# A change to a kernel

A Trainium2 kernel in raw Bass. Each change is traced through the code before it is run; then its result is given, and at the end why.

## The inputs

From the reference program:

~~~python
kernel_name = 'mk_conv_attn_hybrid_d2_conv_nhwc768_r2_c5be90'
~~~

The reference program's inputs, by name, type and shape:

~~~text
x: float32 [4, 32, 32, 384]
L0_conv_in_proj_w: float32 [384, 384]
L0_conv_conv_w: float32 [192, 1, 3, 3]
L0_conv_conv_b: float32 [192]
L0_conv_x_proj_w: float32 [4, 56, 192]
L0_conv_dt_projs_w: float32 [4, 192, 24]
L0_conv_dt_projs_b: float32 [4, 192]
L0_conv_A_logs: float32 [768, 16]
L0_conv_Ds: float32 [768]
L0_conv_out_norm_g: float32 [192]
L0_conv_out_norm_b: float32 [192]
L0_conv_out_proj_w: float32 [384, 192]
L1_attn_w_qkv: float32 [384, 1152]
L1_attn_b_qkv: float32 [1152]
L1_attn_w_proj: float32 [384, 384]
L1_attn_b_proj: float32 [384]
L1_ffn_router_w: float32 [384, 8]
L1_ffn_w1: float32 [8, 384, 1536]
L1_ffn_b1: float32 [8, 1536]
L1_ffn_w2: float32 [8, 1536, 384]
L1_ffn_b2: float32 [8, 384]
~~~

## The kernel

This version passes the check below. Parts that the changes do not touch are left out, as marked.

~~~python
from contextlib import ExitStack
import concourse.bass as bass
from concourse import mybir
ALU = mybir.AluOpType
ACT = mybir.ActivationFunctionType
AX = mybir.AxisListType
F32 = mybir.dt.float32
BF16 = mybir.dt.bfloat16
U32 = mybir.dt.uint32
B, HW, C, DI, N, R, K = 4, 32, 384, 192, 16, 24, 4
S = HW * HW
T = B * S
P = 128
CT = C // P
H2 = P // 2
J = DI // H2
NP = B // 2
NQ = NP * 2 * J
OJ = 2 * J
PART = 3
DR = 2 * R
SR = 2 * N
BR = PART * SR
UN = 2 * N
HALF = S // 2
DELTA_AT = (8, 9, 11, 12)
POOL_AT = 12
# ... lines 28 to 34 stand in the diff
TB = S // P
NH = 12
HD = C // NH
# ... lines 38 to 40 left out
CPT = CAP // P
# ... lines 42 to 44 left out
CW = C + 2
TURN_AT = 1
class Count:
    def __init__(self, eng, sem):
        self.eng, self.sem, self.base, self.n, self.loop, self.per = eng, sem, 0, 0, None, 0
    def enter(self, i, per):
        self.base, self.n, self.loop, self.per = self.base + self.n, 0, i, per
# ... lines 52 to 54 left out
    def step(self, ins):
        ins.then_inc(self.sem, 1)
        self.n += 1
        v = self.base + self.n
# ... lines 59 to 64 stand in the diff
    def take(self, *dims, dtype=F32, rows=P):
        n = 1
        for d in dims:
            n *= d
        cols = n // 2 if dtype == BF16 else n
        assert self.at + cols <= self.end, (self.at, cols, self.end)
        v = self.arena[0:rows, self.at:self.at + cols]
        self.at += cols
        if dtype != F32:
            v = v.bitcast(dtype)
        if len(dims) > 1:
            names = [f"d{i}" for i in range(len(dims))]
            v = v.rearrange(f"p ({' '.join(names)}) -> p {' '.join(names)}", **dict(zip(names[1:], dims[1:])))
        return v
def hybrid_block_kernel(nc, a, out):
# ... lines 80 to 85 stand in the diff
        COLS = 53200
# ... lines 87 to 93 stand in the diff
        a_neg = always.take(OJ, 2, N)
        dt_bias = always.take(OJ, 2, 1)
        d_sum = always.take(OJ, 1)
        d_two = always.take(2, OJ)
        conv_b, norm_g, norm_b = always.take(J), always.take(J), always.take(J)
        b1_col, bq_col = always.take(E, MT), always.take(CT)
        sel_lhs = always.take(N, P, dtype=BF16)
# ... lines 101 to 107 stand in the diff
        w_in, conv_w = ra.take(CT, 2, J, P), ra.take(J, TAPS)
        gn_sel, gn_back = ra.take(CT, GRP), ra.take(CT, P)
        bst, mv, chan = ra.take(2, CT, 2, 6), ra.take(2, CT, 2), ra.take(2, CT, 2)
        gst, gaff, caff = ra.take(2, 4), ra.take(2, 2), ra.take(2, CT, 2)
        rw = Region(arena, BCD, COLS - CPT * CW)
        z_sb, xpad, conv_diag = rw.take(J, S), rw.take(J, PADW, PADW), rw.take(J, PE_TAPS, P)
        tap_sum = rw.take(2, S)
# ... lines 115 to 125 stand in the diff
        r4 = Region(arena, R4, COLS - CPT * CW)
        w_out, mean_w = r4.take(J, C), r4.take(P)
        z4, yt, ysq, yg, rst4 = r4.take(J, HALF), r4.take(J, HALF), r4.take(J, HALF), r4.take(J, HALF), r4.take(HALF)
        x2 = Region(arena, XY - NT * CW, XY).take(NT, CW)
        r5 = Region(arena, R4 + CT * M, COLS)
        xn5, xnT = r5.take(2, C + 1), r5.take(CT, S)
# ... lines 132 to 146 left out
        tstat, trstd, tbst, tmv = rg.take(NT, 2), rg.take(NT, 1), rg.take(4, 6), rg.take(4, 2)
# ... lines 148 to 157 left out
        to_row, from_row = r6.take(2, CPT, dtype=U32), r6.take(2, CPT, dtype=U32)
        g_slot = r6.take(2, CPT)
        ps = ctx.enter_context(nc.psum_tensor("ps", [P, 8, 512], F32))
        def pair_of_banks(b):
            return ps[:, b:b + 2, :].rearrange("p b c -> p (b c)")
# ... lines 163 to 168 stand in the diff
        pool_set, dve_c, act_c = sem("pool_set"), sem("dve_chain"), sem("act_chain")
        a_cut, a_exp, setup = sem("a_clamped"), sem("a_exp"), sem("dve_setup")
        chan_ok, grp_ok, gaff_ok, caff_ok, xn_ok = (sem(n) for n in ("channel_stats", "group_sums", "group_affine", "channel_affine", "xn_ready"))
# ... lines 172 to 178 stand in the diff
        b_ok, c_ok, c_free, dec_ok = (sem(n) for n in ("b_spread", "c_spread", "c_copied", "decay_ready"))
        p1_ok, sc_ok, p2_ok, ya_ok, yev_ok = (sem(n) for n in ("input_ready", "scanned", "readout_ready", "y_added", "y_evacuated"))
        ld4, ld_t, ld_z, yt_ok, mean_ok, yc_ok, sq_ok, var_ok, yn_ok, af_ok, yg_ok, op_ok, ta_ok = (sem(n) for n in (
            "ld_w4", "ld_tokens", "ld_z", "yt_ready", "mean_filled", "centred", "squared", "var_filled", "normed",
            "affine_done", "gated", "outproj_filled", "tokens_added"))
        ld5, xn5_ok, tp_ok, tpc_ok, gr_ok, gc_ok, xk_ok, xkc_ok, vk_ok, bd_ok, m_ok, mc_ok, we_ok, wec_ok, bro_ok = (sem(n) for n in (
            "ld_w5", "tokens_normed", "turned", "turned_copied", "gram_added", "gram_copied", "xk_filled", "xk_copied", "vk_added", "vk_masked",
            "m_filled", "m_copied", "weff_filled", "weff_copied", "bias_row"))
        at_ok, ta2_ok, x2_ok, t2_ok, t2c_ok, lg_ok, lgc_ok = (sem(n) for n in (
            "attn_filled", "attn_added", "x2_ready", "x2_turned", "x2_turned_copied", "logits_filled", "logits_copied"))
        x2s_ok = sem("x2_stored")
        passed = sem("passed")
        gvar_ok, gstd_ok, std_ok = sem("group_var"), sem("group_std"), sem("std_ready")
        tvar_ok, tstd_ok = sem("token_var"), sem("token_std")
        shift_ok, rexp_ok, hot_ok, cum_ok, idx_ok = (sem(n) for n in ("logits_shifted", "router_exp", "one_hot", "cumsum_filled", "slots_ready"))
        zero_st, scat, ld_w, ld_xe, ld_b2 = sem("zeros_stored"), sem("scattered"), [sem("ld_set0"), sem("ld_set1")], sem("ld_slots"), sem("ld_b2")
        xt_ok, xtc_ok, h_ok, hg_ok, o_ok, ob_ok, og_ok, yo_st = (sem(n) for n in (
            "slots_turned", "slots_turned_copied", "h_filled", "h_gelu", "o_filled", "o_biased", "o_gelu", "rows_scattered"))
        meta_ok, res_ld, fin_ok = sem("slot_owner"), sem("residuals_in"), sem("final_ready")
        tok_st, out_st = sem("tokens_kept"), sem("tokens_out")
        CONSTS = [
            (ident, "ident"), (ones, "ones"), (a_neg, "a_logs"), (dt_bias, "dt_bias"), (d_two, "ds"),
# ... lines 201 to 205 left out
        PLACED = 16 * 2 * PART
        block = ctx.enter_context(nc.Block())
        def settled(eng):
# ... lines 209 to 215 stand in the diff
            for dst, name in CONSTS:
                sp.dma_start(dst, a[name]).then_inc(ld_c, 16)
            sp.wait_ge(pool_set, 4)
            for e in range(E):
                sp.dma_start(slot_in[e * CAP:(e + 1) * CAP].rearrange("(p i) c -> p (i c)", i=CPT), blank.rearrange("p i c -> p (i c)")).then_inc(zero_st, 16)
            def store_z(p):
                for r in range(2):
                    sp.wait_ge(ev_free, 3 + p * 9 + (3 * r + 3))
                    lo = H2 * (1 - r)
                    sp.dma_start(z_dram[p, H2 * r:H2 * r + H2], z_sb[lo:lo + H2]).then_inc(z_st[r], 16)
            with nc.sync.Fori(0, NP - 1) as p:
                store_z(p)
                sp.wait_ge(ip_ok, 1 + p * 9 + 6)
# ... lines 229 to 242 stand in the diff
                sp.wait_ge(z_st[r], 1 + 16 * NP)
            sp.dma_start(w_out, a["w_out"]).then_inc(ld4, 16)
            sp.dma_start(mean_w, a["mean_w"]).then_inc(ld4, 16)
            sp.dma_start(z4, z_dram[0, :, :, 0:HALF]).then_inc(ld_z, 16)
            sp.dma_start(tok, a["x_tok"]).then_inc(ld_t, 16)
            sp.wait_ge(zero_st, 16 * E)
            for dst, name in ((w_kv, "w_kv"), (w_qT, "w_qT"), (w_p, "w_p"), (bkv, "b_kv"), (head_mask, "head_mask"),
                              (rt_w, "router_w"), (bproj[0:1], "b_proj"), (rank8, "rank"), (tri, "tri")):
                sp.dma_start(dst, a[name]).then_inc(ld5, 16)
# ... lines 252 to 258 stand in the diff
            out_v, tok_v = out.rearrange("(i p) c -> p i c", p=P), tok_dram.rearrange("(i p) c -> p i c", p=P)
            for b in range(B):
                sp.wait_ge(ta2_ok, 1 + b * TB + TB)
                rows_b = tok[:, b * TB:(b + 1) * TB]
# ... lines 263 to 266 left out
            sp.wait_ge(scat, 16 * NT)
            slot_in_v = slot_in.rearrange("(e i p) c -> e p i c", i=CPT, p=P)
            sp.dma_start(xe, slot_in_v[0]).then_inc(ld_xe, 16)
            sp.dma_start(b2_bc, a["b2"].rearrange("e c -> (e c)").partition_broadcast(P)).then_inc(ld_b2, 16)
# ... lines 271 to 285 left out
            sp.wait_ge(yo_st, 16 * NT)
        @block.gpsimd
        def _(pool):
# ... lines 289 to 292 left out
            nc.gpsimd.iota(token, [[P, NT]], base=0, channel_multiplier=1).then_inc(token_ok, 1)
            pool.sem_inc(p2_ok, RING)
            pool.sem_inc(x2s_ok, 2)
            with nc.gpsimd.Fori(0, NP) as p:
                for j in range(J):
                    pool.wait_ge(ev_free, 3 + p * 9 + (6 + j + 1))
                    nc.gpsimd.tensor_copy(xy[:, p * OJ + (J + j), :].rearrange("p (w h) -> p w h", h=HW),
                                          xy[:, p * OJ + j, :].rearrange("p (h w) -> p w h", w=HW)).then_inc(xT_ok, 1)
# ... lines 301 to 317 stand in the diff
            with nc.gpsimd.Fori(0, B) as b:
                for i in range(TB):
# ... lines 320 to 323 left out
            pool.wait_ge(x2s_ok, 2 + NT)
            for i in range(NT):
                pool.indirect_dma_start(out=slot_in, out_offset=bass.IndirectOffsetOnAxis(ap=slot_s[:, i:i + 1], axis=0),
# ... lines 327 to 348 left out
        def _(act):
            chain = Count(act, act_c)
            act.sem_inc(ev_free, 3)
            act.sem_inc(dts_ok, 2)
            act.sem_inc(c_free, 1)
            act.sem_inc(tpc_ok, 2)
            for s in (t2c_ok, lgc_ok, og_ok):
                act.sem_inc(s, 1)
            act.wait_ge(ld_c, LD_C)
            act.wait_ge(a_cut, 1)
            nc.scalar.activation(a_neg, a_neg, ACT.Exp).then_inc(a_exp, 1)
            act.wait_ge(pool_set, 4)
            with nc.scalar.Fori(0, NP) as p:
                for r in range(2):
                    act.wait_ge(gvar_ok, p * 2 + (r + 1))
                    nc.scalar.activation(gaff[0:GRP, r, 0:1], gst[0:GRP, r, 3:4], ACT.Sqrt, bias=eps_col[0:GRP]).then_inc(gstd_ok, 1)
                    act.wait_ge(z_st[r], 1 + p * 16)
                    for j in range(J):
                        n = 3 * r + j
                        lo, zlo = H2 * r, H2 * (1 - r)
                        act.wait_ge(ip_ok, 1 + p * 9 + (n + 1))
                        nc.scalar.activation(xpad[lo:lo + H2, j, 1:1 + HW, 1:1 + HW],
                                             SLOT3[n % 3][lo:lo + H2].rearrange("p (h w) -> p h w", w=HW),
                                             ACT.Copy).then_inc(xh_ok, 1)
                        nc.scalar.activation(z_sb[zlo:zlo + H2, j], SLOT3[n % 3][zlo:zlo + H2], ACT.Silu).then_inc(ev_free, 1)
                for j in range(J):
                    act.wait_ge(conv_ok, p * J + (2 + j + 1))
                    settled(act)
                    nc.scalar.activation(xy[:, p * OJ + j, :], SLOT3[j], ACT.Silu, bias=conv_b[:, j:j + 1]).then_inc(ev_free, 1)
            def delta_weights(q, dr):
                nc.scalar.activation(wdt_cur[0:DR, dr], dt_w[0:DR, q % OJ, dr, :], ACT.Copy).then_inc(wdt_ok, 1)
            delta_weights(0, 0)
            with nc.scalar.Fori(0, NP) as p:
                for k in range(K):
                    o, dr = k % 2, k // 2
# ... lines 384 to 389 stand in the diff
            u_made = [None]
            def delta_parts(q, dr, step):
                jq = q * 2 + dr
                bias = dt_bias[:, q % OJ, dr, :]
                if step == 0:
# ... lines 395 to 397 left out
                    settled(act)
                    nc.scalar.activation(dlt[:, dr], C_PS, ACT.Identity, bias=bias).then_inc(dtev_ok, 1)
# ... lines 400 to 402 left out
                elif step == 2:
                    act.wait_ge(act_c, u_made[0])
                    nc.scalar.activation(dux[:, dr], t_abs, ACT.Exp, scale=-1.0).then_inc(u_ok, 1)
# ... lines 406 to 408 left out
            def units(q, first, last):
                for u in range(UN):
                    dr, n = divmod(u, N)
# ... lines 412 to 421 stand in the diff
                    act.wait_ge(c_ok, U + 1)
                    act.wait_ge(p2_ok, U + 1)
                    nc.scalar.activation(c_sb[:, u % RING], C_PS, ACT.Copy).then_inc(c_free, 1)
                    if not (last and dr):
# ... lines 426 to 430 left out
            for r in range(2):
                act.wait_ge(z_st[r], 1 + 16 * NP)
# ... lines 433 to 440 stand in the diff
            with nc.scalar.Fori(1, NQ - 1) as q:
                chain.enter(q - 1, PER)
                units(q, False, False)
            chain.leave(NQ - 2)
            units(NQ - 1, False, True)
            with nc.scalar.Fori(0, 2 * NP) as c:
# ... lines 447 to 457 left out
            nc.scalar.activation(trstd.rearrange("p i s -> p (i s)"), tstat[:, :, 1], ACT.Sqrt, bias=eps_col).then_inc(tstd_ok, 1)
            def turned(b, i):
                act.wait_ge(tp_ok, b * TB + (2 + i + 1))
                act.wait_ge(at_ok, 1 + b * TB)
                nc.scalar.activation(xnT[:, :, i * P:(i + 1) * P],
                                     ps[:, i % 2, 0:C].rearrange("p (t c) -> p t c", t=CT), ACT.Copy).then_inc(tpc_ok, 1)
            def x2_turned(b, i, bank):
                act.wait_ge(t2_ok, b * TB + (i + 2))
                act.wait_ge(lg_ok, b * TB + (i + 1))
                nc.scalar.activation(x2T[:, i % 2], ps[:, bank, 0:C].rearrange("p (t c) -> p t c", t=CT),
                                     ACT.Copy).then_inc(t2c_ok, 1)
            def logits_out(b):
                act.wait_ge(lg_ok, b * TB + (2 + TB))
                settled(act)
                nc.scalar.activation(logit[:, bass.ts(b, TB), :], ps[:, 7, C:C + TB * E].rearrange("p (i e) -> p i e", e=E),
                                     ACT.Copy).then_inc(lgc_ok, 1)
            def image(b, first):
# ... lines 475 to 483 left out
                for t in range(CT):
                    act.wait_ge(m_ok, b * CT + (t + 1))
                    ins = nc.scalar.activation(m_sb[:, t], ps[:, 2 + t, 0:C], ACT.Copy)
                ins.then_inc(mc_ok, 1)
                for cb, bank in enumerate((5, 0, 1)):
                    act.wait_ge(we_ok, b * (CT + 1) + (cb + 2))
                    ins = nc.scalar.activation(w_eff[:, cb], ps[:, bank, 0:C], ACT.Copy)
# ... lines 491 to 502 left out
            nc.scalar.activation(logit, logit, ACT.Exp).then_inc(rexp_ok, 1)
            act.wait_ge(idx_ok, 1)
            def slots_turned(e, s):
                for t in range(CT):
                    act.wait_ge(xt_ok, e * CT + (t + 1))
                    nc.scalar.activation(xeT[:, s, t], ps[:, t, :], ACT.Copy).then_inc(xtc_ok, 1)
            def expert(e, s, first, last):
# ... lines 510 to 518 left out
                for i in range(CPT):
                    act.wait_ge(ob_ok, 1 + e * CPT + (i + 1))
                    nc.scalar.activation(yo[:, i], y_pre[:, i % 2], ACT.Gelu_apprx_tanh).then_inc(og_ok, 1)
                    if i == TURN_AT and not last:
# ... lines 523 to 526 left out
            with nc.scalar.Fori(1, E // 2 - 1) as g:
                for s in range(2):
                    expert(g * 2 + s, s, False, False)
            expert(E - 2, 0, False, False)
# ... lines 531 to 537 stand in the diff
            for s in (ip_ok, var_ok, at_ok, op_ok):
                pe.sem_inc(s, 1)
            pe.wait_ge(ld_c, LD_C)
            pe.wait_ge(setup, 1)
            with nc.tensor.Fori(0, NP) as p:
# ... lines 543 to 571 left out
            pe.wait_ge(ev_free, 3 + 9 * NP)
            pe.wait_ge(xT_ok, J * NP)
            with nc.tensor.Fori(0, NP) as p:
                for k in range(K):
                    o = k % 2
                    pe.wait_ge(split_ok, p * (2 * K) + (2 * k + 1))
                    pe.wait_ge(dts_ok, p * K + (k + 1))
                    for h in range(2):
                        for j in range(J):
                            mm = pe.matmul(SLOT3[k % 2][:, h * 512:(h + 1) * 512], xproj_w[:, k, j],
                                           xy[:, p * OJ + (o * J + j), h * 512:(h + 1) * 512],
                                           start=(j == 0), stop=(j == J - 1))
                    mm.then_inc(xp_ok, 1)
            def spread(q, u, m, dst):
# ... lines 586 to 592 stand in the diff
                for h in range(2):
                    mm = pe.matmul(C_PS[:, h * 512:(h + 1) * 512], wdt_cur[0:DR, dr],
                                   dts[0:DR, q // J, dr, h * 512:(h + 1) * 512], start=True, stop=True)
                mm.then_inc(dt_ok, 1)
            def add_y(q, u):
                if u == 0 and not (isinstance(q, int) and q == 0):
# ... lines 599 to 605 stand in the diff
                if u >= LAG:
                    add_y(q, u - LAG)
# ... lines 608 to 618 stand in the diff
                        pe.wait_ge(dtev_ok, q * 2 + (dr + 2))
                    pe.wait_ge(c_free, U + 1)
                    spread(q, u, 1, C_PS).then_inc(c_ok, 1)
                    if not after_dt:
                        add_trailing_y(q, u, first)
                    if n == DT_AT and not (last and dr):
                        pe.wait_ge(c_free, U + 2)
                        delta_product(q + dr, 1 - dr)
            pe.wait_ge(dts_ok, 2 + 1)
# ... lines 628 to 635 stand in the diff
                tile_steps(q, False, False)
            tile_steps(NQ - 1, False, True)
            for u in range(UN - LAG, UN):
                add_y(NQ - 1, u)
# ... lines 640 to 645 left out
            def square_sums(c):
                pe.wait_ge(sq_ok, c * J + J)
# ... lines 648 to 678 stand in the diff
                for t in range(CT):
                    mm = pe.transpose(ps[:, i % 2, t * P:(t + 1) * P], xn5[:, i % 2, t * P:(t + 1) * P], ident)
# ... lines 681 to 794 left out
            with nc.tensor.Fori(0, E // 2 - 1) as g:
# ... lines 796 to 800 left out
        def _(dve):
            chain = Count(dve, dve_c)
# ... lines 803 to 809 stand in the diff
            nc.vector.tensor_scalar(a_neg, a_neg, A_LOG_MAX, None, ALU.min).then_inc(a_cut, 1)
            for j in range(J):
                for tap in range(PE_TAPS):
                    nc.vector.tensor_scalar(conv_diag[:, j, tap], ident, conv_w[:, j, tap:tap + 1], None, ALU.mult)
            nc.vector.tensor_tensor(d_sum.rearrange("p q one -> p (q one)"), d_two[:, 0], d_two[:, 1], ALU.add).then_inc(setup, 1)
            dve.wait_ge(a_exp, 1)
            nc.vector.tensor_scalar(a_neg, a_neg, -1.0, None, ALU.mult).then_inc(setup, 1)
            with nc.vector.Fori(0, NP) as p:
                chain.enter(p, 2 * 8 + J * (TAPS - PE_TAPS))
                for r in range(2):
                    dve.wait_ge(ld_x[r], p * 16 + 16)
                    for t in range(CT):
                        for h in range(2):
                            ins = nc.vector.bn_stats(bst[:, r, t, h], xt[:, r, t, h * 512:(h + 1) * 512])
                    chain.link(ins)
                    settled(dve)
                    for t in range(CT):
                        ins = nc.vector.bn_aggr(mv[:, r, t], bst[:, r, t].rearrange("p h s -> p (h s)"))
# ... lines 828 to 838 left out
                    nc.vector.scalar_tensor_tensor(out=gaff[0:GRP, r, 1:2], in0=g[:, 0:1], scalar=-1.0,
                                                   in1=gaff[0:GRP, r, 0:1], op0=ALU.mult, op1=ALU.mult).then_inc(gaff_ok, 1)
                    dve.wait_ge(caff_ok, p * 2 + (r + 1))
                    chain.link(nc.vector.tensor_copy(caff[:, r], ps[:, 7, 0:2 * CT].rearrange("p (t s) -> p t s", s=2)))
                    for t in range(CT):
                        ins = nc.vector.tensor_scalar(xt[:, r, t], xt[:, r, t], caff[:, r, t, 0:1], caff[:, r, t, 1:2], ALU.mult, ALU.add)
                    ins.then_inc(xn_ok, 1)
                for j in range(J):
# ... lines 847 to 858 left out
                    nc.vector.tensor_tensor(SLOT3[j], SLOT3[j], tap_sum[:, j % 2], ALU.add).then_inc(conv_ok, 1)
            chain.leave(NP)
            with nc.vector.Fori(0, NP) as p:
                for k in range(K):
                    dve.wait_ge(split_ok, p * (2 * K) + (2 * k + 2))
                    dve.wait_ge(hi_ok, p * K + (k + 1))
                    nc.vector.tensor_tensor(rest[H2:P, k % 2], SLOT3[k % 2][H2:P], parts[H2:P, k % 2, 0],
                                            ALU.subtract).then_inc(split_ok, 1)
                    dve.wait_ge(mid_ok, p * K + (k + 1))
                    nc.vector.tensor_tensor(parts[H2:P, k % 2, 2], rest[H2:P, k % 2], parts[H2:P, k % 2, 1],
                                            ALU.subtract).then_inc(split_ok, 1)
            def delta(q, dr, step):
                jq = q * 2 + dr
                if step == 0:
                    dve.wait_ge(u_ok, jq + 1)
                    nc.vector.tensor_scalar(t_w, dux[:, dr], 1.0, None, ALU.add).then_inc(w_ok, 1)
                elif step == 1:
                    dve.wait_ge(w_ok, jq + 1)
                    nc.vector.scalar_tensor_tensor(out=t_abs, in0=t_w, scalar=-1.0, in1=dux[:, dr],
                                                   op0=ALU.add, op1=ALU.subtract).then_inc(lost_ok, 1)
                elif step == 2:
                    dve.wait_ge(ln_ok, jq + 1)
                    nc.vector.scalar_tensor_tensor(out=dlt[:, dr], in0=dlt[:, dr], scalar=0.0, in1=t_w,
                                                   op0=ALU.max, op1=ALU.add).then_inc(pd_ok, 1)
                elif step == 3:
# ... lines 884 to 890 stand in the diff
            def scans(q, first, last):
                for u in range(UN):
                    dr, n = divmod(u, N)
                    U = q * UN + u
                    if n == 0:
# ... lines 896 to 907 stand in the diff
                    if n in DELTA_AT and not (last and dr):
                        delta(q + dr, 1 - dr, DELTA_AT.index(n))
# ... lines 910 to 912 left out
            with nc.vector.Fori(1, NQ - 1) as q:
                scans(q, False, False)
            scans(NQ - 1, False, True)
            evacuate_y(NQ - 1)
            dve.wait_ge(yev_ok, NQ)
            def add_orders(c):
                p, h = c // 2, c % 2
                dve.wait_ge(yg_ok, 1 + c * J)
                for j in range(J):
                    nc.vector.tensor_tensor(yt[:, j].rearrange("p (h w) -> p h w", w=HW),
                                            xy[:, p * OJ + j, :].rearrange("p (h w) -> p h w", w=HW)[:, bass.ts(h, HW // 2), :],
                                            xy[:, p * OJ + (J + j), :].rearrange("p (w h) -> p h w", h=HW)[:, bass.ts(h, HW // 2), :],
                                            ALU.add).then_inc(yt_ok, 1)
# ... lines 926 to 929 left out
            def scale_down(c):
                dve.wait_ge(std_ok, c + 1)
                chain.link(nc.vector.reciprocal(rst4, rst4))
                for j in range(J):
                    nc.vector.tensor_tensor(yt[:, j], yt[:, j], rst4, ALU.mult).then_inc(yn_ok, 1)
            def gate_y(c):
                dve.wait_ge(ld_z, c * 16 + 16)
                dve.wait_ge(op_ok, 1 + c * 8)
# ... lines 938 to 979 stand in the diff
            dve.sem_inc(tvar_ok, 1)
            dve.wait_ge(tstd_ok, 1)
            chain.link(nc.vector.reciprocal(trstd, trstd))
            dve.wait_ge(ld5, 16 * 9)
            def attend(b, g):
                for i in range(4 * g, 4 * g + 4):
                    dve.wait_ge(at_ok, 1 + b * TB + (i + 1))
                    row = tok[:, b * TB + i, :]
                    nc.vector.tensor_tensor(row, row, ps[:, 3 + i % 2, 0:C], ALU.add).then_inc(ta2_ok, 1)
            def stats(b, g):
                dve.wait_ge(ta2_ok, 1 + b * TB + (4 * g + 4))
                settled(dve)
                for i in range(4 * g, 4 * g + 4):
                    ins = nc.vector.bn_stats(bst5[:, i], tok[:, b * TB + i, :])
                chain.link(ins)
                settled(dve)
                for i in range(4 * g, 4 * g + 4):
                    ins = nc.vector.bn_aggr(mv5[:, i], bst5[:, i])
                ins.then_inc(tvar_ok, 1)
            def normalise(b, g):
# ... lines 1000 to 1003 left out
                for i in range(4 * g, 4 * g + 4):
                    nc.vector.tensor_scalar(x2_cur[:, i], tok[:, b * TB + i, :], mv5[:, i, 0:1], rstd5[:, i],
                                            ALU.subtract, ALU.mult).then_inc(x2_ok, 1)
            chain.link(nc.vector.memset(xn5[:, :, C:C + 1], 1.0))
            def token_norm(b, i):
                dve.wait_ge(gr_ok, b * TB + (i + 1))
                nc.vector.tensor_scalar(xn5[:, i % 2, 0:C], tok[:, b * TB + i, :], tstat[:, b * TB + i, 0:1],
                                        trstd[:, b * TB + i, :], ALU.subtract, ALU.mult).then_inc(xn5_ok, 1)
            def image(b, last):
# ... lines 1013 to 1017 left out
                for t, bank in enumerate((5, 0, 1)):
                    dve.wait_ge(xk_ok, b * (CT + 1) + (t + 2))
                    ins = nc.vector.scalar_tensor_tensor(out=xk[:, t], in0=bkv[:, 0], scalar=gram[:, t, C:C + 1],
# ... lines 1021 to 1055 left out
            for e in range(E):
                ins = nc.vector.tensor_tensor_scan(run[:, :, e], ones[:, 0:NT], tot[:, :, e], 0.0, ALU.mult, ALU.add)
# ... lines 1058 to 1098 left out
def _layouts(i):
# ... lines 1100 to 1115 left out
    for im in range(2):
# ... lines 1117 to 1123 left out
    for im in range(2):
# ... lines 1125 to 1131 left out
    rows = lambda v: v.reshape((CT, P) + v.shape[1:]).swapaxes(0, 1)
# ... lines 1133 to 1141 left out
    row = np.arange(BR)
# ... lines 1143 to 1171 left out
~~~

## The check

Each version is built for the chip and then run in the instruction-level simulator with its race detector on. The run must end, and the outputs must be finite and agree with the reference within bounds. A version can fail by a data race, a semaphore race, a deadlock, NaN or inf, wrong values, a read of memory that it has not written, or a refusal by the build. The simulator fills memory that was never written with NaN and refuses most reads of bytes that still belong to an earlier tile.

## Change 1, to the kernel above

~~~diff
--- before.py
+++ after.py
@@ -28,7 +28,11 @@
 DT_AT = 4
 ACT_AT = (5, 6, 7, 10)
 RING = 4
-LAG = 3
+HRING = 8
+LAG = 4
+ON_POOL = (2, 5, 8, 11, 14)
+LEAD = 3
+AHEAD = 4
 PADW = HW + 2
 TAPS, PE_TAPS = 9, 5
 NT = T // P
@@ -59,6 +63,12 @@
         return v if self.loop is None else self.loop * self.per + v
     def link(self, ins):
         self.eng.wait_ge(self.sem, self.step(ins))
+def pool_units(u):
+    return u // N * len(ON_POOL) + sum(n in ON_POOL for n in range(u % N))
+POOL_UNITS = [u for u in range(UN) if u % N in ON_POOL]
+VEC_UNITS = UN - len(POOL_UNITS)
+def fed(slot, before=UN):
+    return sum(u % HRING == slot for u in POOL_UNITS if u < before)
 class Region:
     def __init__(self, arena, start, end):
         self.arena, self.at, self.end = arena, start, end
@@ -80,6 +90,8 @@
     with ExitStack() as ctx:
         def sem(name):
             return ctx.enter_context(nc.semaphore(name))
+        bc_dram = nc.dram_tensor("bc_parts", (2 * NP, BR, 2, 2, S), BF16, kind="Internal").ap()
+        b_dram = nc.dram_tensor("b_rows", (2 * NP, 2, SR, S), F32, kind="Internal").ap()
         z_dram = nc.dram_tensor("z_scratch", (NP, P, J, S), F32, kind="Internal").ap()
         slot_in = nc.dram_tensor("slot_in", (E * CAP, CW), F32, kind="Internal").ap()
         tok_dram = nc.dram_tensor("tokens", (T, C), F32, kind="Internal").ap()
@@ -87,7 +99,7 @@
         arena = ctx.enter_context(nc.sbuf_tensor("arena", [P, COLS], F32))
         ALWAYS = 3700
         XY = ALWAYS + NQ * S
-        BCD = XY + 16 * S
+        BCD = XY + 12 * S
         always = Region(arena, 0, ALWAYS)
         ident, ones = always.take(P), always.take(P)
         eps_col = always.take(1)
@@ -101,7 +113,7 @@
         dt_w = always.take(OJ, 2, P)
         xy = Region(arena, ALWAYS, XY).take(NQ, S)
         rb = Region(arena, XY, BCD)
-        bc = rb.take(2 * NP, 2, 2, S, dtype=BF16)
+        bc = rb.take(2, 2, 2, S, dtype=BF16)
         dts = rb.take(2 * NP, 2, S)
         ra = Region(arena, XY, BCD)
         xt = ra.take(2, CT, S)
@@ -115,11 +127,12 @@
         xproj_w = rw.take(K, J, P)
         parts = rw.take(2, PART, S, dtype=BF16)
         rest = rw.take(2, S)
+        rows = rw.take(2, S)
         blank = Region(arena, COLS - CPT * CW, COLS).take(CPT, CW)
         rs = Region(arena, BCD, COLS - CPT * CW)
         t_abs, t_w = rs.take(S), rs.take(S)
         dlt, dux, decay = rs.take(2, S), rs.take(2, S), rs.take(RING, S)
-        hst, c_sb = rs.take(RING, S), rs.take(RING, S)
+        hst, c_sb = rs.take(HRING, S), rs.take(RING, S)
         wdt_cur = rs.take(2, P)
         tok = Region(arena, XY, BCD).take(NT, C)
         R4 = XY + NT * C
@@ -163,6 +176,9 @@
         SLOT3 = [pair_of_banks(b) for b in (0, 2, 4)]
         B_PS = [pair_of_banks(0), pair_of_banks(2)]
         C_PS, Y_PS = pair_of_banks(4), pair_of_banks(6)
+        OP_PAIR, OP_BACK, OP_SEEN = (2, 4, 6, 4), (8, 4, 8, 4), 8
+        def op_bank(i, r):
+            return OP_PAIR[i] + r
         TAIL_T2 = (0, 1)
         ld_c, ld_x, z_st = sem("ld_consts"), [sem("ld_x0"), sem("ld_x1")], [sem("z_stored0"), sem("z_stored1")]
         token_ok = sem("token_numbers")
@@ -172,7 +188,9 @@
         ip_ok, ev_free, xh_ok, xT_ok = sem("slot_filled"), sem("slot_free"), sem("xh_padded"), sem("x_by_columns")
         xp_ok, hi_ok, mid_ok, split_ok, dts_ok = (sem(n) for n in ("xproj_filled", "split_hi", "split_mid", "split_steps", "dt_rows_copied"))
         conv_ok = sem("taps_added")
-        bc_st = [sem("bc_placed0"), sem("bc_placed1")]
+        bc_st, bc_ld = [sem("bc_stored0"), sem("bc_stored1")], sem("bc_loaded")
+        rows_ok, rows_st, in_ok = sem("rows_copied"), [sem("rows_stored0"), sem("rows_stored1")], sem("input_on_pool")
+        b_ld = [sem(f"b_row{i}") for i in range(HRING)]
         wdt_ok, dt_ok, dtev_ok, lost_ok, ln_ok = (sem(n) for n in ("dt_weights", "dt_filled", "dt_evacuated", "lost_part", "ln_ready"))
         d_ok, du_ok, pd_ok = sem("delta_ready"), sem("delta_x_ready"), sem("delta_uncorrected")
         u_ok, w_ok = sem("u_ready"), sem("w_ready")
@@ -209,7 +227,7 @@
             eng.sem_inc(passed, 1)
         @block.sync
         def _(sp):
-            for s in (*z_st, *bc_st):
+            for s in (*z_st, *bc_st, *rows_st):
                 sp.sem_inc(s, 1)
             for r in range(2):
                 sp.dma_start(xt[:, r], a["xT"][r]).then_inc(ld_x[r], 16)
@@ -229,14 +247,39 @@
                 for r in range(2):
                     sp.dma_start(xt[:, r], a["xT"][p * 2 + (2 + r)]).then_inc(ld_x[r], 16)
             store_z(NP - 1)
-            with nc.sync.Fori(0, NP) as p:
+            def load_bc(po):
+                sp.dma_start(bc[0:BR, po % 2], bc_dram[po]).then_inc(bc_ld, 16)
+            for p in range(NP):
                 for k in range(K):
                     o, dr = k % 2, k // 2
                     sp.wait_ge(split_ok, p * (2 * K) + (4 + 2 * k + 2))
                     for part in range(PART):
                         for m in range(2):
-                            sp.dma_start(bc[part * SR:part * SR + SR, p * 2 + o, dr, m, :],
+                            sp.dma_start(bc_dram[p * 2 + o, part * SR:part * SR + SR, dr, m],
                                          parts[H2 + m * SR:H2 + m * SR + SR, k % 2, part]).then_inc(bc_st[k % 2], 16)
+                    sp.wait_ge(rows_ok, p * K + (k + 1))
+                    sp.dma_start(b_dram[p * 2 + o, dr], rows[H2:H2 + SR, k % 2]).then_inc(rows_st[k % 2], 16)
+                if p == 0:
+                    for o in range(2):
+                        sp.wait_ge(bc_st[o], 1 + K // 2 * PLACED)
+                    load_bc(0)
+                    load_bc(1)
+            def b_row(q, u):
+                dr, n = divmod(u, N)
+                sp.wait_ge(ya_ok, q * UN + u + 1)
+                for im in range(2):
+                    sp.dma_start(hst[H2 * im:H2 * im + H2, u % HRING],
+                                 b_dram[q // J, dr, im * N + n].partition_broadcast(H2)).then_inc(b_ld[u % HRING], 16)
+            for k in range(2):
+                sp.wait_ge(z_st[k], 1 + 16 * NP)
+                sp.wait_ge(bc_st[k], 1 + K * NP // 2 * PLACED)
+                sp.wait_ge(rows_st[k], 1 + K * NP // 2 * 16)
+            for U in range(NQ * UN):
+                if U % UN in POOL_UNITS:
+                    b_row(U // UN, U % UN)
+                if U % (J * UN) == 0 and J * UN <= U < 3 * J * UN:
+                    sp.wait_ge(c_ok, U)
+                    load_bc(U // (J * UN) + 1)
             sp.wait_ge(yev_ok, NQ)
             sp.wait_ge(du_ok, 2 * NQ)
             for r in range(2):
@@ -252,7 +295,7 @@
             with nc.sync.Fori(1, 2 * NP) as c:
                 sp.wait_ge(yg_ok, 1 + c * J)
                 sp.dma_start(z4, z_dram[c // 2, :, :, bass.ts(c % 2, HALF)]).then_inc(ld_z, 16)
-            sp.wait_ge(ta_ok, 4 + NT)
+            sp.wait_ge(ta_ok, OP_SEEN + NT)
             w1_v = a["w1"].rearrange("e (t p) m -> e p t m", p=P)
             w2_v = a["w2"].rearrange("e (t p) c -> e p t c", p=P)
             sp.dma_start(w1[0], w1_v[0]).then_inc(ld_w[0], 16)
@@ -301,17 +344,30 @@
             def delta_x(q, dr):
                 pool.wait_ge(d_ok, q * 2 + (dr + 1))
                 nc.gpsimd.tensor_tensor(dux[:, dr], dlt[:, dr], xy[:, q, :], ALU.mult).then_inc(du_ok, 1)
+            def make_input(q, u):
+                dr, slot = u // N, u % HRING
+                pool.wait_ge(du_ok, q * 2 + (dr + 1))
+                pool.wait_ge(b_ld[slot], q * (32 * fed(slot)) + 32 * (fed(slot, u) + 1))
+                nc.gpsimd.tensor_tensor(hst[:, slot], hst[:, slot], dux[:, dr], ALU.mult).then_inc(in_ok, 1)
             def read_outs(q, last):
                 for u in range(UN):
                     dr, n = divmod(u, N)
                     U = q * UN + u
+                    if u + LEAD < UN:
+                        if u + LEAD in POOL_UNITS:
+                            make_input(q, u + LEAD)
+                    elif not last and u + LEAD - UN in POOL_UNITS:
+                        make_input(q + 1, u + LEAD - UN)
                     pool.wait_ge(sc_ok, U + 3)
                     pool.wait_ge(c_free, U + 2)
-                    nc.gpsimd.tensor_tensor(hst[:, u % RING], hst[:, u % RING], c_sb[:, u % RING], ALU.mult).then_inc(p2_ok, 1)
+                    nc.gpsimd.tensor_tensor(hst[:, u % HRING], hst[:, u % HRING], c_sb[:, u % RING], ALU.mult).then_inc(p2_ok, 1)
                     if n == POOL_AT and not (last and dr):
                         delta_x(q + dr, 1 - dr)
             pool.wait_ge(xT_ok, NP * J)
             delta_x(0, 0)
+            for u in range(LEAD):
+                if u in POOL_UNITS:
+                    make_input(0, u)
             with nc.gpsimd.Fori(0, NQ - 1) as q:
                 read_outs(q, False)
             read_outs(NQ - 1, True)
@@ -384,6 +440,8 @@
                     act.wait_ge(xp_ok, p * K + (k + 1))
                     act.wait_ge(bc_st[k % 2], p * (K * PLACED // 2) + (1 + k // 2 * PLACED))
                     nc.scalar.activation(parts[H2:P, k % 2, 0], SLOT3[k % 2][H2:P], ACT.Copy).then_inc(hi_ok, 1)
+                    act.wait_ge(rows_st[k % 2], p * (K * 16 // 2) + (1 + k // 2 * 16))
+                    nc.scalar.activation(rows[H2:H2 + SR, k % 2], SLOT3[k % 2][H2:H2 + SR], ACT.Copy).then_inc(rows_ok, 1)
                     nc.scalar.activation(dts[0:DR, p * 2 + o, dr, :], SLOT3[k % 2][0:DR], ACT.Copy).then_inc(dts_ok, 1)
                     act.wait_ge(split_ok, p * (2 * K) + (4 + 2 * k + 1))
                     nc.scalar.activation(parts[H2:P, k % 2, 1], rest[H2:P, k % 2], ACT.Copy).then_inc(mid_ok, 1)
@@ -412,10 +470,12 @@
                     U = q * UN + u
                     if n == 0:
                         act.wait_ge(d_ok, q * 2 + (dr + 1))
-                    if not (first and u < RING):
-                        act.wait_ge(sc_ok, U + (3 - RING))
+                    kept = 2 if n in ON_POOL else RING
+                    dst = B_PS[u % 2] if n in ON_POOL else decay[:, u % RING]
+                    if not (first and u < kept):
+                        act.wait_ge(sc_ok, U + (3 - kept))
                         settled(act)
-                    nc.scalar.activation(decay[:, u % RING], dlt[:, dr], ACT.Exp,
+                    nc.scalar.activation(dst, dlt[:, dr], ACT.Exp,
                                          scale=a_neg[:, q % OJ, dr, n:n + 1]).then_inc(dec_ok, 1)
                     if n == ACT_AT[0] and not (last and dr):
                         delta_parts(q + dr, 1 - dr, 0)
@@ -433,8 +493,9 @@
             for step in range(len(ACT_AT)):
                 delta_parts(0, 0, step)
             act.wait_ge(split_ok, 4 + 2 * K * NP)
-            for b in bc_st:
-                act.wait_ge(b, 1 + K * NP // 2 * PLACED)
+            for k in range(2):
+                act.wait_ge(bc_st[k], 1 + K * NP // 2 * PLACED)
+                act.wait_ge(rows_st[k], 1 + K * NP // 2 * 16)
             act.wait_ge(setup, 2)
             units(0, True, False)
             PER = 2
@@ -531,7 +592,7 @@
             expert(E - 1, 1, False, True)
         @block.tensor
         def _(pe):
-            pe.sem_inc(ya_ok, RING)
+            pe.sem_inc(ya_ok, HRING)
             for s in (tp_ok, gr_ok, lg_ok, o_ok):
                 pe.sem_inc(s, 2)
             pe.sem_inc(t2_ok, 1)
@@ -586,7 +647,7 @@
                 dr, n = divmod(u, N)
                 for h in range(2):
                     mm = pe.matmul(dst[:, h * 512:(h + 1) * 512], sel_lhs[0:BR, n],
-                                   bc[0:BR, q // J, dr, m, h * 512:(h + 1) * 512], start=True, stop=True)
+                                   bc[0:BR, q % OJ // J, dr, m, h * 512:(h + 1) * 512], start=True, stop=True)
                 return mm
             def delta_product(q, dr):
                 pe.wait_ge(wdt_ok, q * 2 + (dr + 1))
@@ -599,7 +660,7 @@
                     pe.wait_ge(yev_ok, q)
                 pe.wait_ge(p2_ok, q * UN + (u + 1 + RING))
                 for h in range(2):
-                    mm = pe.matmul(Y_PS[:, h * 512:(h + 1) * 512], ident, hst[:, u % RING, h * 512:(h + 1) * 512],
+                    mm = pe.matmul(Y_PS[:, h * 512:(h + 1) * 512], ident, hst[:, u % HRING, h * 512:(h + 1) * 512],
                                    start=(u == 0), stop=(u == UN - 1))
                 mm.then_inc(ya_ok, 1)
             def add_trailing_y(q, u, first):
@@ -608,11 +669,14 @@
                 elif not first:
                     add_y(q - 1, UN - LAG + u)
             def tile_steps(q, first, last):
+                if not first and not last:
+                    pe.wait_ge(bc_ld, 16 * (q // J + 1))
                 for u in range(UN):
                     dr, n = divmod(u, N)
                     U = q * UN + u
-                    pe.wait_ge(sc_ok, U + 1)
-                    spread(q, u, 0, B_PS[u % 2]).then_inc(b_ok, 1)
+                    if n not in ON_POOL:
+                        pe.wait_ge(sc_ok, U + 1)
+                        spread(q, u, 0, B_PS[u % 2]).then_inc(b_ok, 1)
                     after_dt = n == DT_AT + 1 and not (last and dr)
                     if after_dt:
                         add_trailing_y(q, u, first)
@@ -628,8 +692,7 @@
             delta_product(0, 0)
             pe.wait_ge(split_ok, 4 + 2 * K * NP)
             pe.wait_ge(dts_ok, 2 + K * NP)
-            for b in bc_st:
-                pe.wait_ge(b, 1 + K * NP // 2 * PLACED)
+            pe.wait_ge(bc_ld, 16 * 2)
             pe.wait_ge(dtev_ok, 1)
             tile_steps(0, True, False)
             with nc.tensor.Fori(1, NQ - 1) as q:
@@ -648,31 +711,34 @@
                 for j in range(J):
                     mm = pe.matmul(ps[:, 1, :], mean_w, ysq[:, j], start=(j == 0), stop=(j == J - 1))
                 mm.then_inc(var_ok, 1)
-            def out_proj(c, r, tiles):
-                lo = H2 * r
-                pe.wait_ge(yg_ok, 1 + c * J + J)
-                for i in tiles:
-                    pe.wait_ge(ta_ok, c * 8 + (4 * r + i + 1))
-                    for j in range(J):
-                        mm = pe.matmul(ps[:, 2 + i, 0:C], yg[lo:lo + H2, j, i * P:(i + 1) * P], w_out[lo:lo + H2, j],
+            def out_proj(c, i):
+                if i == 0:
+                    pe.wait_ge(yg_ok, 1 + c * J + J)
+                for r in range(2):
+                    pe.wait_ge(ta_ok, c * 8 + (OP_SEEN + 2 * i + r + 1 - OP_BACK[i]))
+                for j in range(J):
+                    for r in range(2):
+                        lo, hi = H2 * r, H2 * r + H2
+                        mm = pe.matmul(ps[:, op_bank(i, r), 0:C], yg[lo:hi, j, i * P:(i + 1) * P], w_out[lo:hi, j],
                                        start=(j == 0), stop=(j == J - 1))
-                    mm.then_inc(op_ok, 1)
+                        if j == J - 1:
+                            mm.then_inc(op_ok, 1)
             def gated_steps(c, last):
-                out_proj(c, 0, range(2))
+                out_proj(c, 0)
+                out_proj(c, 1)
                 if not last:
                     mean_sums(c + 1)
-                out_proj(c, 0, range(2, 4))
-                out_proj(c, 1, range(1))
+                out_proj(c, 2)
                 if not last:
                     square_sums(c + 1)
-                out_proj(c, 1, range(1, 4))
+                out_proj(c, 3)
             mean_sums(0)
             square_sums(0)
             with nc.tensor.Fori(0, 2 * NP - 1) as c:
                 gated_steps(c, False)
             gated_steps(2 * NP - 1, True)
             pe.wait_ge(ld5, 16 * 9)
-            pe.wait_ge(ta_ok, 4 + NT)
+            pe.wait_ge(ta_ok, OP_SEEN + NT)
             def turn(b, i):
                 pe.wait_ge(xn5_ok, b * TB + (i + 1))
                 pe.wait_ge(tpc_ok, b * TB + (i + 1))
@@ -803,7 +869,7 @@
             dve.sem_inc(split_ok, 4)
             dve.sem_inc(conv_ok, 2)
             dve.sem_inc(sc_ok, 2)
-            dve.sem_inc(ta_ok, 4)
+            dve.sem_inc(ta_ok, OP_SEEN)
             for s in (yg_ok, ta2_ok, bd_ok, ob_ok):
                 dve.sem_inc(s, 1)
             dve.wait_ge(ld_c, LD_C)
@@ -884,7 +950,7 @@
                     dve.wait_ge(pd_ok, jq + 1)
                     nc.vector.tensor_tensor(dlt[:, dr], dlt[:, dr], t_abs, ALU.subtract).then_inc(d_ok, 1)
             def evacuate_y(q):
-                dve.wait_ge(ya_ok, q * UN + (UN + RING))
+                dve.wait_ge(ya_ok, q * UN + (UN + HRING))
                 dve.wait_ge(du_ok, q * 2 + 2)
                 nc.vector.scalar_tensor_tensor(out=xy[:, q, :], in0=xy[:, q, :], scalar=d_sum[:, q % OJ, :], in1=Y_PS,
                                                op0=ALU.mult, op1=ALU.add).then_inc(yev_ok, 1)
@@ -896,12 +962,19 @@
                         dve.wait_ge(du_ok, q * 2 + (dr + 1))
                     if u == LAG and not first:
                         evacuate_y(q - 1)
-                    dve.wait_ge(b_ok, U + 1)
-                    nc.vector.tensor_tensor(B_PS[u % 2], B_PS[u % 2], dux[:, dr], ALU.mult).then_inc(p1_ok, 1)
-                    dve.wait_ge(p1_ok, U + 1)
-                    dve.wait_ge(dec_ok, U + 1)
-                    dve.wait_ge(ya_ok, U + 1)
-                    h, f, x = hst[:, u % RING], decay[:, u % RING], B_PS[u % 2]
+                    h, slot = hst[:, u % HRING], B_PS[u % 2]
+                    if n in ON_POOL:
+                        f, x = slot, h
+                        dve.wait_ge(in_ok, q * len(POOL_UNITS) + (pool_units(u) + 1))
+                        dve.wait_ge(dec_ok, U + 1)
+                    else:
+                        f, x = decay[:, u % RING], slot
+                        seen = q * VEC_UNITS + (u - pool_units(u) + 1)
+                        dve.wait_ge(b_ok, seen)
+                        nc.vector.tensor_tensor(x, x, dux[:, dr], ALU.mult).then_inc(p1_ok, 1)
+                        dve.wait_ge(p1_ok, seen)
+                        dve.wait_ge(dec_ok, U + 1)
+                        dve.wait_ge(ya_ok, U + 1)
                     if dr:
                         h, f, x = h[:, ::-1], f[:, ::-1], x[:, ::-1]
                     nc.vector.tensor_tensor_scan(h, f, x, 0.0, ALU.mult, ALU.add).then_inc(sc_ok, 1)
@@ -938,42 +1011,46 @@
                 for j in range(J):
                     dve.wait_ge(af_ok, c * J + (j + 1))
                     nc.vector.tensor_tensor(yg[:, j], yt[:, j], z4[:, j], ALU.mult).then_inc(yg_ok, 1)
-            def add_tokens(c, r, tiles):
-                first = (c // 2) * (2 * TB) + (c % 2) * 4 + r * TB
+            def add_tokens(c, tiles):
+                first = (c // 2) * (2 * TB) + (c % 2) * 4
+                lo, n = min(tiles), len(tiles)
                 for i in tiles:
-                    dve.wait_ge(op_ok, 1 + c * 8 + (4 * r + i + 1))
-                    row = tok[:, first + i, :]
-                    nc.vector.tensor_tensor(row, row, ps[:, 2 + i, 0:C], ALU.add).then_inc(ta_ok, 1)
-                dve.wait_ge(ta_ok, c * 8 + (4 + 4 * r + max(tiles) + 1))
+                    for r in range(2):
+                        dve.wait_ge(op_ok, 1 + c * 8 + (2 * i + r + 1))
+                        row = tok[:, first + r * TB + i, :]
+                        nc.vector.tensor_tensor(row, row, ps[:, op_bank(i, r), 0:C], ALU.add).then_inc(ta_ok, 1)
+                dve.wait_ge(ta_ok, c * 8 + (OP_SEEN + 2 * (lo + n)))
                 settled(dve)
                 for i in tiles:
-                    ins = nc.vector.bn_stats(tbst[:, i], tok[:, first + i, :])
+                    for r in range(2):
+                        ins = nc.vector.bn_stats(tbst[:, r * n + i - lo], tok[:, first + r * TB + i, :])
                 chain.link(ins)
                 settled(dve)
-                for i in tiles:
-                    ins = nc.vector.bn_aggr(tmv[:, i], tbst[:, i])
+                for k in range(2 * n):
+                    ins = nc.vector.bn_aggr(tmv[:, k], tbst[:, k])
                 chain.link(ins)
-                lo, hi = min(tiles), max(tiles) + 1
-                chain.link(nc.vector.tensor_copy(tstat[:, bass.ds(first + lo, hi - lo), :], tmv[:, lo:hi]))
+                settled(dve)
+                for r in range(2):
+                    ins = nc.vector.tensor_copy(tstat[:, bass.ds(first + r * TB + lo, n), :], tmv[:, r * n:r * n + n])
+                chain.link(ins)
             def gated_steps(c, last):
                 if not last:
                     add_orders(c + 1)
-                add_tokens(c, 0, range(2))
+                add_tokens(c, range(2))
                 if not last:
                     centre(c + 1)
-                add_tokens(c, 0, range(2, 4))
-                add_tokens(c, 1, range(1))
+                add_tokens(c, range(2, 3))
                 if not last:
                     scale_down(c + 1)
                     gate_y(c + 1)
-                add_tokens(c, 1, range(1, 4))
+                add_tokens(c, range(3, 4))
             add_orders(0)
             centre(0)
             scale_down(0)
             gate_y(0)
             dve.wait_ge(ld_t, 16)
             with nc.vector.Fori(0, 2 * NP - 1) as c:
-                chain.enter(c, 13)
+                chain.enter(c, 10)
                 gated_steps(c, False)
             chain.leave(2 * NP - 1)
             gated_steps(2 * NP - 1, True)
~~~

### Trace

1. Hunks in order.
- Constants: HRING 8, LAG 3→4, ON_POOL, LEAD.
- Helpers `pool_units`, `fed`.
- DRAM scratch `bc_dram`, `b_dram`.
- BCD drops by 4·S, and `bc` halves to two slots. New `rows`; `hst` has 8 slots.
- `op_bank` tables. New semaphores `bc_ld`, `rows_ok`, `rows_st`, `in_ok`, `b_ld[8]`.
- SP: parts go to DRAM, `load_bc`, `b_row`.
- Pool: `make_input`.
- ACT: `rows` copy; exp goes to `B_PS` for pool units.
- PE: `ya_ok` base 8, `bc` slot index, skipped B spreads, paired out-projection.
- DVE: scans take two forms; `add_tokens` is regrouped, chain count 10.

2. Space. XY = 3700 + 12·1024 = 15988 and BCD = 28276. `rb` holds bc 4096 + dts 8192 = 12288 columns, exactly the region. `tok` is 32·384 = 12288, also exact. `rs` is 2+4+4+8+4 = 22S = 22528, plus 256, ending at 51060; before it was 32372 + 18432 + 256 = 51060, the same end. The printed `rw` takes total 3072+3468+1920+2048+1536+3072+2048+2048 = 19212, below 22784. It fits.

3. New overlaps. R4 now equals BCD, so `w_out`, `mean_w` and `z4` land on `t_abs`, `t_w` and part of `dlt`. SP loads them after `sp.wait_ge(yev_ok, NQ)`, which follows every add, scan and exp. The first `b_row` writes slot 2, at offsets 12288–13312 of the region, over `parts`. SP first waits for all of `bc_st` and `rows_st`, whose stores follow the last split. `rows` (17164–19212) meets slots 6 and 7 and `c_sb`; ACT waits `rows_st` before its units, and DVE follows through `dec_ok`.

4. Row copies. ACT at k=2 waits `rows_st[0]` ≥ 17, which is the base 1 plus the k=0 store. The final count is 1 + 4·2//2·16 = 65, and the waits match. `b_dram[q // J, dr, im * N + n]` has q//J = 2p+o, the index of the store. The row order inside the selector is in omitted lines.

5. Can the `rows` copy collide with DVE? `hi_ok` fires on the preceding ACT copy; then ACT reads `SLOT3[k % 2][H2:H2 + SR]`, partitions 64–95. DVE, released by `hi_ok`, reads `SLOT3[k % 2][H2:P]`. Nothing orders these two reads of one bank and quadrant. The old companion read, `[0:DR]`, was partitions 0–47, other quadrants. The Trainium skill's PSUM page lists read against read as a collision on silicon. Both only read, so no byte depends on their order. Whether the simulator's detector counts a pair of reads is not shown. This remains an open hazard.

6. The `hst` ring. `b_row(q,u)` waits `ya_ok` ≥ U+1 with base 8, so add U−8 is finished. Pool units are u = 2,5,8,11,14,18,21,24,27,30, in slots 2,5,0,3,6 twice. Pool waits `b_ld[slot]`: u=2 of q=0 needs 32, u=18 needs 64, u=2 of q=1 needs 96. Each 32 is two complete DMAs. The next load of a slot comes 16 units later and waits for add 8 units back, itself after the earlier scan. No mixture of increments can satisfy one.

7. `in_ok` and `b_ok`. In q=1, u=2, DVE waits `in_ok` ≥ 11; Pool has made ten plus this one. For u=3, `seen` = 22 + 3 − 1 + 1 = 25: vector units 0,1,3 after 22. Both match. The last tile skips inputs beyond u=31.

8. `B_PS` sharing. At u=2, ACT waits `sc_ok` ≥ 3, base 2, so scan 0 is done. PE at u=4 waits `sc_ok` ≥ 5, so scan 2 has finished with the slot. The pool form scans PSUM `f` and SBUF `x`, one PSUM input. Output and `x` are the same view in the same order, reversed or not. Decay slots are free because U−4's scan is awaited.

9. Is `dux` overwritten under `make_input`? For dr=0, unit 14 is prepared at Pool step 11; ACT overwrites `dux[:, 0]` at u=23 after scan 19, which follows scan 14 and its `in_ok`. For dr=1, unit 30 precedes the overwrite at u=7 of the next tile in the same way.

10. Deadlock. Pool at v needs the row for v+3, needing add v−5, whose p2 is earlier in Pool's order. PE issues that add at v−1, needing only scan v−3 and copy v−2. At the boundary, v=31 prepares the next tile's u=2, and its `delta_x` ran at v=28. PE's add 31 falls at u=3 and DVE evacuates at u=4, before PE's add 0 waits `yev_ok`. The cycle stays open.

11. `bc` slots. Loads 0 and 1 are awaited as 32. At U=96 SP waits `c_ok` ≥ 96, then overwrites slot 0, used by q=0..2 and next by q=6..8. At U=192 load 3 replaces slot 1. PE issues B before C in a unit, so C's count covers both readers.

12. Can load 3 help meet the wait for load 2? Load 3 is issued after `c_ok` ≥ 192, and PE at q=6 waits `bc_ld` ≥ 48. Nothing printed makes SP itself wait on `bc_ld` between the two loads. If load 2 were still unfinished, its missing increments could be supplied by load 3. Load 2 has 96 units of work to land, so in normal timing 48 is reached long before.

13. Output projection. Tile 1 waits adds ≥ 8c−1+r, the previous tile 3 in banks 4 and 5; tile 3 waits adds ≥ 8c+3+r, tile 1 of this round. Tiles 0 and 2 wait for their own previous round. Row tiles r=0 and r=1 use separate banks. `gate_y(c+1)` waits all eight `op_ok` of c, and PE's tile 3 needs only tile 1's adds and squares already issued.

14. Statistics. `tbst` indices run 0..3 for two tiles and 0..1 for one. Three groups with three links each plus one reciprocal give 10, the number in `chain.enter`. The token columns `first + r * TB + lo` match rows and statistics. `ta_ok` finishes at 8+32, as both final waits ask.

15. Weighing. Values, counts, space and progress all close. Two possible faults remain: the paired reads of step 5, met first, and the `bc_ld` doubt of step 12. Neither changes values on the expected schedule, and neither is certain to be reported. The riskiest new access otherwise is the DMA into a live ring slot, closed by `sp.wait_ge(ya_ok, q * UN + u + 1)`. The forecast is a narrow pass, with a reported PSUM conflict as the main alternative.

Verdict before the run: it passes the check (chance of passing: 56 in 100).

### Result

The version failed with a data race.

~~~text
PsumBankConflict: PSUM bank conflict (core 0): DVE READ(ps) and the earlier Activation READ(ps) both use PSUM bank 0, partitions 64-95, and nothing orders them: the earlier instruction is Activation instruction #38 and engine DVE is only synchronized with Activation instructions through #37.
Prior Instruction I-1713 : ACT Activation wait:S[rows_stored0]>=R[Activation_tmp_1710] out=[dt.float32@arena_set+3450240:[[53200, 32], [1, 1024]]] in=[dt.float32@ps_set+262144:[[4096, 32], [1, 1024]], 0, 1, 0] func=ActivationFunctionType.Copy  update:S[rows_copied]++1
Current Instruction I-6325 : DVE TensorTensor wait:S[split_hi]>=R[DVE_tmp_6322] out=[dt.float32@arena_set+3448192:[[53200, 64], [1, 1024]]] in=[dt.float32@ps_set+262144:[[4096, 64], [1, 1024]], dt.bfloat16@arena_set+6890240:[[106400, 64], [1, 1024]]] op=AluOpType.subtract  update:S[split_steps]++1
~~~

## Trying a fix

Step 5 found it: Activation #38, I-1713, is the `rows` copy; `hi_ok` carries DVE's I-6325 only through #37. DVE must also wait `rows_ok`, already counted per k. Step 12's doubt about `bc_ld` is taken up too: each load must await its predecessors.

~~~diff
--- before.py
+++ after.py
@@ -249,4 +249,5 @@
             store_z(NP - 1)
             def load_bc(po):
+                sp.wait_ge(bc_ld, 16 * po)
                 sp.dma_start(bc[0:BR, po % 2], bc_dram[po]).then_inc(bc_ld, 16)
             for p in range(NP):
@@ -929,4 +930,5 @@
                     dve.wait_ge(split_ok, p * (2 * K) + (2 * k + 2))
                     dve.wait_ge(hi_ok, p * K + (k + 1))
+                    dve.wait_ge(rows_ok, p * K + (k + 1))
                     nc.vector.tensor_tensor(rest[H2:P, k % 2], SLOT3[k % 2][H2:P], parts[H2:P, k % 2, 0],
                                             ALU.subtract).then_inc(split_ok, 1)
~~~

`rows_ok` reaches p·K + k + 1 only when the conflicting copy has ended, and that copy needs just the store from two k earlier, so no cycle forms. In `load_bc`, load 3 now waits for load 2's sixteen increments, so 48 cannot be a mixture; load 0 waits for zero. No count or space changes. What remains is a fault in the later phases that the early stop hid; a pass is likelier. Chance of passing: 77 in 100.

The patched version passed the check.

The run confirms that the patched version, not run on a chip, passes; the `bc_ld` line was not tested alone. `rows_ok` orders the row copy before DVE's subtraction and so cures the conflict. "each load must await its predecessors" is too broad: load 2 already follows PE's wait for 32, and that wait covers loads 0 and 1. The row copy "needs just the store" omits `xp_ok` and `bc_st`; neither needs DVE's subtraction of the same k, so there is still no cycle.

## Why change 1 failed

Two engines that access one PSUM bank and 32-partition quadrant must be ordered. The rule comes from the message and from the Trainium skill's PSUM page, which includes reads against reads. Before the change, ACT's other read of the slot was `[0:DR]`, in other quadrants, so `hi_ok` alone was enough. A chip would be harmed too if the reads overlapped: that page measured error status 1004 and mostly wrong data for colliding readers.

The trace in hindsight. Step 5 found the exact pair, then left it an "open hazard" because "Both only read, so no byte depends on their order". That is false by the PSUM page, where colliding reads return wrong data. Step 15 repeats it as "Neither changes values on the expected schedule" and forecasts a pass. DVE's missing wait was visible in the printed order, and an unordered pair does not need an unlucky schedule to be reported.

For step 12, SP in change 1 does not itself wait on `bc_ld` between load 2 and load 3. Time to land is not order. The patched version makes SP see 48 before it issues load 3. No printed run reported the mixture of step 12. The recounted space, row-store, ring, input-count, projection and chain figures in steps 2, 4, 6, 7, 13 and 14 hold.

To carry over. When a new PSUM access is placed after the instruction whose increment releases another engine, compare bank and 32-partition quadrant with that engine's accesses. Where both match, the pair is a conflict, read against read included, unless waits order the two instructions one way or the other.
